# A change to a kernel

A Trainium2 kernel in raw Bass. Each change is traced through the code before it is run; then its result is given, and at the end why.

## The inputs

From the reference program:

~~~python
kernel_name = 'mk_adaln_attn_ffn_d2_seqx_r8_e5ac83'
~~~

The reference program's inputs, by name, type and shape:

~~~text
x: float32 [8, 128, 512]
itok_B_1_14: int32 [8]
itok_B_3_7: int32 [8]
itok_B_9_3973: int32 [8]
itok_Bx16_0_63: int32 [8, 16]
itok_B_207_1644: int32 [8]
L0_cond_weight: float32 [16, 512, 512]
L0_attn_Wq: float32 [512, 512]
L0_attn_Wk: float32 [512, 512]
L0_attn_Wv: float32 [512, 512]
L0_attn_Wo: float32 [512, 512]
L0_cond2_A: float32 [8, 512, 16]
L0_cond2_B: float32 [8, 16, 512]
L0_ffn_A_w: float32 [512, 512]
L0_ffn_B_w: float32 [512, 512]
L0_ffn_Wq_w: float32 [16, 512]
L0_ffn_keys: float32 [64, 16]
L1_cond_conv_w: float32 [1, 1, 5]
L1_attn_w_qkv: float32 [512, 6144]
L1_attn_w_o: float32 [4096, 512]
L1_cond2_Wq: float32 [4096, 512]
L1_cond2_Wk: float32 [1024, 512]
L1_cond2_Wv: float32 [1024, 512]
L1_cond2_Wo: float32 [512, 4096]
L1_cond2_q_norm_w: float32 [128]
L1_cond2_k_norm_w: float32 [128]
L1_cond2_k_cache: float32 [64, 32, 8, 128]
L1_cond2_v_cache: float32 [64, 32, 8, 128]
L1_ffn_gamma: float32 [512]
L1_ffn_beta: float32 [512]
L1_ffn_w1: float32 [512, 512]
L1_ffn_b1: float32 [512]
L1_ffn_w3: float32 [512, 512]
L1_ffn_b3: float32 [512]
~~~

## The kernel

This version passes the check below. Parts that the changes do not touch are left out, as marked.

~~~python
from contextlib import ExitStack
import numpy as np
import concourse.bass as bass
from concourse import mybir
ALU = mybir.AluOpType
ACT = mybir.ActivationFunctionType
AX = mybir.AxisListType.X
F32 = mybir.dt.float32
F32R = mybir.dt.float32r
BF16 = mybir.dt.bfloat16
I32 = mybir.dt.int32
P = 128
B = 8
D = 512
# ... lines 15 to 44 left out
NKEPT, NCONST0 = (max(b for _, b in _cols.values()) for _cols in (CONST_COLS, CONST0_COLS))
# ... lines 46 to 81 left out
    def link(self, ins, after=None):
# ... lines 83 to 93 left out
def build(nc, T):
    ctx = ExitStack()
    with ctx:
# ... lines 97 to 101 left out
        def bank(k, n=512, a=0):
            return PS[:, k, a:a + n]
        consts = sb("consts", [P, NKEPT])
        x_res = sb("x_res", [P, B, D])
        identb = sb("identb", [P, P], BF16)
# ... lines 107 to 256 left out
        def pe_layer0(pe, turn_gated, project_q_head, project_kv1, turn_k1, scores1, turn_probs1, weigh1, project_out1):
# ... lines 258 to 300 left out
            def scores(b, u):
# ... lines 302 to 322 left out
                for c in range(4):
                    for r in range(4):
                        rows = slice(32 * r, 32 * r + 32)
                        pe.matmul(heads(PS[32 * c:32 * c + 32, r, :], 4), identb[rows, rows],
# ... lines 327 to 569 left out
        def dve_layer0(dve, lo_of_gated, lo_of_weights1, lo_of_v1, softmax_max1, normalise1, lo_of_probs1, lo_of_o1, add1):
# ... lines 571 to 656 left out
            def masks():
# ... lines 658 to 664 left out
                dve.tensor_copy(identb[:], ident).then_inc(s_msk, 1)
# ... lines 666 to 1025 left out
        s_chp = sem("pool_chain")
# ... lines 1027 to 1153 left out
        s_dr, s_act, s_gelu = sem("linear1_read"), sem("gelu_input"), sem("gelu")
        s_ev, s_dq, s_fin = sem("linear2_scaled"), sem("linear2_dequantised"), sem("sequence_done")
        s_root, s_ctr = sem("row_roots"), sem("rows_centred")
        s_var, s_ln, s_fi = sem("variances"), sem("rows_normalised"), sem("quant_inputs_loaded")
        def hbank(k, half=0):
            return bank(k).bitcast(BF16)[:, half * D:(half + 1) * D]
        def sp_attentions(sp):
# ... lines 1161 to 1207 left out
            sp.dma_start(wT16.rearrange("p w t n -> p (w t n)"),
                         wT_kept.rearrange("p w t n -> p (w t n)")).then_inc(s_fi, 16)
            sp.dma_start(wrow.rearrange("p w n -> p (w n)"), step_kept.partition_broadcast(P)).then_inc(s_fi, 16)
            sp.wait_ge(a2_wol, GH * G)
            for w, (bias, ln) in enumerate((("b1", "gamma"), ("b3", "beta"))):
                sp.dma_start(lnrow[:, w, :], T[ln].partition_broadcast(P)).then_inc(s_fi, 16)
                sp.dma_start(brow[:, w, :], T[bias].partition_broadcast(P)).then_inc(s_fi, 16)
        wT16 = area(0, KT * D).bitcast(BF16).rearrange("p (w t n) -> p w t n", w=2, t=KT)
# ... lines 1216 to 1241 left out
        def pe_attentions(pe):
# ... lines 1243 to 1367 left out
            def turn_unit(n):
                pe.wait_ge(s_hq, n + 1)
                wait(pe, s_hTc, n)
                for k in range(KT):
                    mm = pe.transpose(hbank(7)[:, k * P:(k + 1) * P], unit_q16[n % 2][:, k * P:(k + 1) * P], identb[:])
# ... lines 1373 to 1480 left out
                for j, (a, e) in enumerate(PARTS):
                    mm = pe.matmul(bank(6), v[a], prT2[e][:, n % 3, :, :].rearrange("p h n -> p (h n)"),
                                   start=(c == 0 and j == 0), stop=(c == CHUNKS and j == 2))
                mm.then_inc(a2_pv, 1)
            def project_out(i):
                pe.wait_ge(a2_ol, i + 1)
                pe.wait_ge(a2_wol, GH * (i // B + 1))
                wait(pe, a2_acc, i)
                if i + 1 < ITEMS:
                    pe.wait_ge(a2_max, 4 * (i + 1) + 4)
                for h in range(GH):
                    for j, (a, c) in enumerate(PARTS):
                        mm = pe.matmul(bank(0), o2[a][:, h, :], w_out[c][:, h, :],
                                       start=(h == 0 and j == 0), stop=(h == GH - 1 and j == 2))
                mm.then_inc(a2_out, 1)
            def step(i):
                scores(i)
                if i + 1 < ITEMS:
                    project_kv(i + 1)
                    turn_cached_k(i + 1)
                if i >= 1:
                    project_out(i - 1)
                else:
                    project_out1(ITEMS - 1)
                if i + ITEMS - FROM_X < B:
                    turn_x(i + ITEMS - FROM_X)
                turn_probs(i, 0)
                turn_probs(i, 1)
                more = i + 2 < ITEMS
                if more:
                    project_q(i + 2, (0, 1))
                if i + 1 < ITEMS:
                    turn_q(i + 1)
                weigh(i, 0)
                turn_probs(i, 2)
                if more:
                    project_q(i + 2, (2,))
                weigh(i, 1)
                if i + 1 < ITEMS:
                    turn_k(i + 1)
                turn_probs(i, 3)
                turn_probs(i, 4)
                b = i - LAST
                if b >= 4:
                    turn_hidden(b - 4, 1, i)
                if more:
                    project_q(i + 2, (3,))
                if b >= 2:
                    turn_hidden(b - 2, 0, i)
                weigh(i, 2)
                if b >= 2:
                    linear(b - 2, 0, 0, i)
                if b >= 4:
                    linear(b - 4, 1, 2, i)
                weigh(i, 3)
                weigh(i, 4)
            def turn_hidden(b, w, i=None, bk=3):
                n = NTH[b, w]
                pe.wait_ge(s_hq, n + 1)
                if i is not None and i + 1 < ITEMS:
                    pe.wait_ge(a2_kcl, i + 2)
                else:
                    pe.wait_ge(a2_max, 4 * ITEMS)
                if i is None:
                    pe.wait_ge(s_hTc, NTH[b - 1, w] + 1)
                    if b == B - 1 and w == 0:
                        pe.wait_ge(a2_acc, ITEMS)
                    elif b == B - 1:
                        pe.wait_ge(s_dr, B - 1)
                for k in range(KT):
                    mm = pe.transpose(hbank(bk, w)[:, k * P:(k + 1) * P], h16[w][:, k * P:(k + 1) * P], identb[:])
                mm.then_inc(s_hT, 1)
            def linear(b, w, bk, i=None):
                pe.wait_ge(s_hTc, NTH[b, w] + 1)
                pe.wait_ge(s_fi, 16 * 6)
                if i is not None and w == 0:
                    pe.wait_ge(a2_acc, i)
                elif i is not None and i + 1 < ITEMS:
                    pe.wait_ge(a2_kTl, i + 2)
                for k in range(KT):
# ... lines 1561 to 1566 stand in the diff
                turn_hidden(6, 0, bk=1)
# ... lines 1568 to 1579 stand in the diff
                step1(i)
            for i in range(ITEMS):
                step(i)
            quantised_end()
        def dve_attentions(dve):
            ch = Chain(dve, s_ch2)
            hh = HD // 2
            def lo_of_gated(b):
                dve.wait_ge(a1_xh, b + 1)
                dve.tensor_tensor(x_lo[:, :, b, :], heads(bank(X_BANK[b]), KT), x_hi[:, :, b, :],
                                  ALU.subtract).then_inc(a1_xl, 1)
            def lo_of_weights1(g, part):
                if (g, part) == (1, 0):
                    dve.wait_ge(a1_wl, QPARTS)
                dve.wait_ge(a1_wh, QPARTS * g + part + 1)
                a, b = (part * P, part * P + P) if part < GH else (GH * HD, QKV)
                dve.tensor_tensor(w_qkv[1][:, :, a:b], stage_qkv[:, :, a:b], w_qkv[0][:, :, a:b],
                                  ALU.subtract).then_inc(a1_wl, 1)
            def lo_of_out_weights1(g, h):
                if (g, h) == (1, 0):
                    dve.wait_ge(a1_wol, GH)
                dve.wait_ge(a1_woh, GH * g + h + 1)
                dve.tensor_tensor(w_out[1][:, h, :], stage_out[:, h, :], w_out[0][:, h, :],
                                  ALU.subtract).then_inc(a1_wol, 1)
            def add_alibi1(i):
                g = i // B
                dve.wait_ge(s_alibi, 16 * (g * GH // ALIBI_PART + 1))
                dve.wait_ge(a1_sc, i + 1)
                ch.mark(dve.tensor_tensor(heads(pr1(i), GH), heads(bank(0), GH), alibi[:, g * GH:(g + 1) * GH, :],
                                          ALU.add))
            def row_max1(i):
                dve.wait_ge(ch.sem, ch.n)
                dve.tensor_reduce(nm1, heads(pr1(i), GH), AX, ALU.min).then_inc(a1_max, 1)
            def softmax_max1(i):
                add_alibi1(i)
                row_max1(i)
            def normalise1(i):
                dve.wait_ge(a1_ex, i + 1)
                ch.link(dve.reciprocal(ri1, rs1))
                dve.tensor_tensor(heads(pr1(i), GH), heads(pr1(i), GH), ri1.unsqueeze(2).broadcast_to([P, GH, P]),
                                  ALU.mult).then_inc(a1_n, 1)
            def add1(i):
                dve.wait_ge(a1_out, i + 1)
                dve.tensor_tensor(x_res[:, i % B, :], bank(0 if i == ITEMS - 1 else 5), x_res[:, i % B, :],
                                  ALU.add).then_inc(a1_acc, 1)
            def lo_of_v1(n):
                dve.wait_ge(a1_kvc, 2 * n + 2)
                dve.tensor_tensor(vo2[1][:, n % 2, :], bank(2, P, P), vo2[0][:, n % 2, :], ALU.subtract).then_inc(a1_vl, 1)
            def lo_of_probs1(i):
                dve.wait_ge(a1_pTh, i + 1)
                dve.tensor_tensor(prT2[1][:, i % 2, :, :].rearrange("p h n -> p (h n)"), bank(4),
                                  prT2[0][:, i % 2, :, :].rearrange("p h n -> p (h n)"), ALU.subtract).then_inc(a1_pTl, 1)
            def lo_of_o1(i):
                dve.wait_ge(a1_oh, i + 1)
                dve.tensor_tensor(o2[1][:].rearrange("p h n -> p (h n)"), bank(6),
                                  o2[0][:].rearrange("p h n -> p (h n)"), ALU.subtract).then_inc(a1_ol, 1)
            def step1(i):
                g, b = group_of(i)
                if i not in AHEAD:
                    softmax_max1(i)
                if i in UNIT_ITEM:
                    unit_steps(UNIT_ITEM.index(i))
                if i - 1 in UNIT_ITEM:
                    quantise_unit(UNIT_ITEM.index(i - 1))
                if i == ITEMS - 5:
                    lo_of_weights(0, 0)
                    lo_of_weights(0, 1)
                if i == ITEMS - 4:
                    lo_of_weights(0, 2)
                if i == ITEMS - 3:
                    lo_of_weights(0, 3)
                if i == ITEMS - 2:
                    dve.wait_ge(s_rope, 1)
                    spread_q(0)
                normalise1(i)
                if b == B - 2 and g < G - 1:
                    lo_of_weights1(g + 1, GH)
                if i >= FROM_X:
                    lo_of_x(i - FROM_X)
                if i == ITEMS - 2:
# ... lines 1660 to 1801 left out
            def step(i):
# ... lines 1803 to 1806 left out
                if q >= 4:
                    hidden_steps(q - 4, 1)
                if q >= 2:
                    hidden_steps(q - 2, 0)
# ... lines 1811 to 1854 left out
                        lo_of_out_weights(g, h)
                if new_weights:
                    lo_of_weights(g + 1, 4)
                if b == B - 3 and g < G - 1:
                    for part in range(3):
                        lo_of_weights(g + 1, part)
                if q >= 1:
                    centre(q - 1)
                    scale_rows(q - 1)
                if q >= 2:
                    dequantise1(q - 2, 0)
            def variance(b):
                if b == 0:
                    dve.wait_ge(a2_kv, LAST + 2)
                    ch.mark(dve.memset(magic[:, 0:1], MAGIC))
                    ch.mark(dve.memset(magic[:, 1:2], -MAGIC))
                dve.wait_ge(a2_acc, LAST + b + 1)
                ch.link(dve.bn_stats(stats[:, b, :], acc2[:, b, :]))
                ch.link(dve.bn_aggr(mv[:, b, :], stats[:, b, :]))
                dve.tensor_scalar(qvar[:, b:b + 1], mv[:, b, 1:2], EPS_LN, None, ALU.add).then_inc(s_var, 1)
            def centre(b):
                dve.wait_ge(s_var, b + 1)
                if b == 0:
                    dve.wait_ge(s_fi, 16 * 6)
                dve.scalar_tensor_tensor(out=acc2[:, b, :], in0=acc2[:, b, :], scalar=mv[:, b, 0:1], in1=lnrow[:, 0, :],
                                         op0=ALU.subtract, op1=ALU.mult).then_inc(s_ctr, 1)
            def hidden_steps(b, w):
                n = NTH[b, w] - UNITS_Q
                if w == 0:
                    dve.wait_ge(s_ln, b + 1)
                else:
                    dve.wait_ge(s_gelu, b + 1)
                row_steps(qstep[:, n:n + 1], qinv[:, n:n + 1], acc2[:, b, :])
            def to_steps(b, w):
                dve.wait_ge(s_qa, NTH[b, w] - UNITS_Q + 1)
                if b:
                    dve.wait_ge(s_hT, NTH[b - 1, w] + 1)
                dve.tensor_scalar(h16[w], acc2[:, b, :], MAGIC, None, ALU.subtract).then_inc(s_hq, 1)
            def quantise_hidden(b, w):
                n = NTH[b, w] - UNITS_Q
                dve.wait_ge(s_qs, NTH[b, w] + 1)
                ch.link(dve.tensor_scalar(acc2[:, b, :], acc2[:, b, :], qinv[:, n:n + 1], MAGIC, ALU.mult, ALU.add))
                dve.wait_ge(s_hT, NTH[b - 1, w] + 1)
                dve.wait_ge(s_hq, NTH[b, w])
                dve.tensor_scalar(h16[w], acc2[:, b, :], MAGIC, None, ALU.subtract).then_inc(s_hq, 1)
            def dequantise1(b, bk):
                n = NTH[b, 0] - UNITS_Q
                dve.wait_ge(s_lin[0], b + 1)
                dve.wait_ge(s_fi, 16 * 6)
                if b == B - 1:
                    dve.wait_ge(s_dr, b)
                dve.scalar_tensor_tensor(out=acc2[:, b, :], in0=bank(bk), scalar=qstep[:, n:n + 1], in1=wrow[:, 0, :],
                                         op0=ALU.mult, op1=ALU.mult).then_inc(s_dr, 1)
                if b == B - 1:
                    dve.wait_ge(s_act, b)
                    dve.wait_ge(s_dr, b + 1)
                    dve.tensor_tensor(acc2[:, b, :], acc2[:, b, :], brow[:, 0, :], ALU.add).then_inc(s_act, 1)
            def scale_rows(b):
                dve.wait_ge(s_root, b + 1)
                dve.wait_ge(s_ctr, b + 1)
                dve.scalar_tensor_tensor(out=acc2[:, b, :], in0=acc2[:, b, :], scalar=qrstd[:, b:b + 1],
                                         in1=lnrow[:, 1, :], op0=ALU.mult, op1=ALU.add).then_inc(s_ln, 1)
            def dequantise2(b, bk):
                n = NTH[b, 1] - UNITS_Q
                dve.wait_ge(s_lin[1], b + 1)
                dve.wait_ge(s_root, B)
                ch.link(dve.scalar_tensor_tensor(out=acc2[:, b, :], in0=bank(bk), scalar=qstep[:, n:n + 1],
                                                 in1=wrow[:, 1, :], op0=ALU.mult, op1=ALU.mult))
                dve.tensor_tensor(x_res[:, b, :], acc2[:, b, :], x_res[:, b, :], ALU.add).then_inc(s_fin, 1)
            def add_hidden(b):
                dve.wait_ge(s_dq, b + 1)
                dve.tensor_tensor(x_res[:, b, :], acc2[:, b, :], x_res[:, b, :], ALU.add).then_inc(s_fin, 1)
            def quantised_end():
                hidden_steps(4, 1)
                lo_of_o(ITEMS - 1)
                hidden_steps(6, 0)
                to_steps(4, 1)
                to_steps(6, 0)
                hidden_steps(5, 1)
                add_hidden(3)
# ... lines 1935 to 1948 stand in the diff
                dequantise2(6, 5)
                dequantise2(7, 7)
            dve_layer0(dve, lo_of_gated, lo_of_weights1, lo_of_v1, softmax_max1, normalise1, lo_of_probs1, lo_of_o1, add1)
            for i in range(GH, ITEMS):
                step1(i)
            dve.wait_ge(s_rope, 1)
            dve.wait_ge(a2_mask, 2 * B)
            for i in range(ITEMS):
                step(i)
            quantised_end()
        def act_attentions(act):
            def gate(b):
                act.wait_ge(s_g8, b + 1)
                if b == 0:
                    act.wait_ge(s_rot, 2 * B)
                    act.wait_ge(s_ang, 2)
                wait(act, a1_xT, b - 1)
                act.activation(hb[:, b % 2, :], x_res[:, b, :], ACT.Copy, scale=gate8[:, b:b + 1]).then_inc(a1_g, 1)
            def hi_of_gated(b):
                act.wait_ge(a1_xT, b + 1)
                act.activation(x_hi[:, :, b, :], heads(bank(X_BANK[b]), KT), ACT.Copy).then_inc(a1_xh, 1)
            def hi_of_weights1(g, part):
                act.wait_ge(a1_w, 16 * (g + 1))
                a, b = (part * P, part * P + P) if part < GH else (GH * HD, QKV)
                if g == 0:
                    act.wait_ge(s_qkv, 3 * B if part == GH else 3 * B - 2)
                elif part < GH:
                    act.wait_ge(a1_q, B * g - GH + part + 1)
                else:
                    act.wait_ge(a1_kv, B * g)
                act.activation(w_qkv[0][:, :, a:b], stage_qkv[:, :, a:b], ACT.Copy).then_inc(a1_wh, 1)
            def hi_of_out_weights1(g, h):
                act.wait_ge(a1_wo, 16 * (g + 1))
                if g:
                    act.wait_ge(a1_out, B * g)
                else:
                    act.wait_ge(s_out, B)
                act.activation(w_out[0][:, h, :], stage_out[:, h, :], ACT.Copy).then_inc(a1_woh, 1)
            def q_head_copy(n):
                u, r = unit_of(n)
                act.wait_ge(a1_q, n + 1)
                wait(act, a1_sc, GH * (u - 1))
                act.activation(qT1[u % 2][:, r, :, :].rearrange("p b n -> p (b n)"),
                               bank(HEAD_BANK[n] if n < 2 * GH else 1), ACT.Copy).then_inc(a1_qc, 1)
            def kv_copies1(n):
                act.wait_ge(a1_kv, n + 1)
                act.activation(kn1[:, n % 2, :], bank(2, P), ACT.Copy).then_inc(a1_kvc, 1)
                act.activation(vo2[0][:, n % 2, :], bank(2, P, P), ACT.Copy).then_inc(a1_kvc, 1)
            def kT_copy1(n):
                act.wait_ge(a1_kT, n + 1)
                act.activation(kT1[:, n % 2, :], bank(3, P), ACT.Copy, scale=-float(HD) ** -0.5).then_inc(a1_kTc, 1)
            def exps1(i):
                act.wait_ge(a1_max, i + 1)
                for h in range(GH):
                    op = act.activation(pr1(i)[:, h * P:(h + 1) * P], pr1(i)[:, h * P:(h + 1) * P], ACT.Exp,
                                        bias=nm1[:, h:h + 1], scale=-1.0, accum_out=rs1[:, h:h + 1])
                op.then_inc(a1_ex, 1)
            def hi_of_probs1(i):
                act.wait_ge(a1_pT, i + 1)
                act.activation(prT2[0][:, i % 2, :, :].rearrange("p h n -> p (h n)"), bank(4), ACT.Copy).then_inc(a1_pTh, 1)
            def hi_of_o1(i):
                act.wait_ge(a1_pv, i + 1)
                wait(act, a1_out, i)
                act.activation(o2[0][:].rearrange("p h n -> p (h n)"), bank(6), ACT.Copy).then_inc(a1_oh, 1)
            def step1(i):
                g, b = group_of(i)
                if i == ITEMS - 5:
                    hi_of_weights(0, 0)
                    hi_of_weights(0, 1)
                if i == ITEMS - 4:
                    hi_of_weights(0, 2)
                if i == ITEMS - 3:
                    hi_of_weights(0, 3)
                if i == ITEMS - 1:
                    k_squares(0)
                exps1(i)
                if i >= FROM_X:
                    hi_of_x(i - FROM_X)
                if i + 1 < ITEMS:
                    kv_copies1(i + 1)
# ... lines 2029 to 2137 left out
            def step(i):
# ... lines 2139 to 2144 left out
                q = i - LAST
                if q >= 4:
                    scale_hidden(q - 4, 1)
                for h in range(GH):
                    exp(i, h)
                if more:
                    k_squares(i + 1)
                    hi_of_own_v(i + 1)
                normalise(i, 2)
                normalise(i, 3)
                if q >= 2:
                    scale_hidden(q - 2, 0)
                if more:
                    hi_of_cached_k(i + 1)
                if i + ITEMS - FROM_X < B:
                    hi_of_x(i + ITEMS - FROM_X)
                hi_of_probs(i, 0)
                hi_of_probs(i, 1)
                if more:
                    hi_of_q(i + 1)
                if new_out:
                    hi_of_out_weights(g, 0)
                hi_of_probs(i, 2)
                if new_out:
                    hi_of_out_weights(g, 1)
                if new_weights:
                    hi_of_weights(g + 1, 3)
                if more:
                    hi_of_own_k(i + 1)
                hi_of_probs(i, 3)
                hi_of_probs(i, 4)
                if new_out:
                    hi_of_out_weights(g, 2)
                    hi_of_out_weights(g, 3)
                if new_weights:
                    hi_of_weights(g + 1, 4)
                if b == B - 3 and g < G - 1:
                    for part in range(3):
                        hi_of_weights(g + 1, part)
                if q >= 4:
                    hidden_copy(q - 4, 1, upto=NTH[q - 2, 0] + 1)
                if q >= 2:
                    hidden_copy(q - 2, 0)
                if q >= 3:
                    gelu(q - 3)
                if after:
                    q_squares(i + 2)
                if q >= 4:
                    scale_linear2(q - 4, 2)
                if q >= 3 and more:
                    act.activation(idle, qinv[:, 0:1], ACT.Exp)
            def scale_hidden(b, w):
                n = NTH[b, w] - UNITS_Q
                act.wait_ge(s_qs, NTH[b, w] + 1)
                act.activation(acc2[:, b, :], acc2[:, b, :], ACT.Identity, bias=magic[:, 0:1],
                               scale=qinv[:, n:n + 1]).then_inc(s_qa, 1)
            def to_bf16_6():
                b, w = 6, 1
                act.wait_ge(s_qa, NTH[7, 0] - UNITS_Q + 1)
                act.wait_ge(s_hT, NTH[b - 1, w] + 1)
                act.wait_ge(s_hq, NTH[b, w])
                act.activation(h16[w], acc2[:, b, :], ACT.Identity, bias=magic[:, 1:2]).then_inc(s_hq, 1)
            def hidden_copy(b, w, bk=3, upto=0):
                act.wait_ge(s_hT, max(NTH[b, w] + 1, upto))
                if b:
                    act.wait_ge(s_lin[w], b)
                act.activation(hT16[w], hbank(bk, w), ACT.Copy).then_inc(s_hTc, 1)
            def gelu(b):
                act.wait_ge(s_act, b + 1)
                act.activation(acc2[:, b, :], acc2[:, b, :], ACT.Gelu).then_inc(s_gelu, 1)
            def scale_linear2(b, bk):
                n = NTH[b, 1] - UNITS_Q
                act.wait_ge(s_lin[1], b + 1)
                act.activation(acc2[:, b, :], bank(bk), ACT.Copy, scale=qstep[:, n:n + 1]).then_inc(s_ev, 1)
            def quantised_end():
                hi_of_o(ITEMS - 1)
                scale_hidden(4, 1)
                scale_hidden(6, 0)
                gelu(5)
                hidden_copy(4, 1)
# ... lines 2225 to 2236 stand in the diff
            for i in range(GH, ITEMS):
                step1(i)
            for i in range(ITEMS):
                step(i)
            quantised_end()
        def pool_paged(pool):
            ch = Chain(pool, s_chp, counted["pool"])
            def load_keys(n):
                g, b = group_of(n)
                wait(pool, a2_kcT, n)
                for c in range(CHUNKS):
                    pool.indirect_dma_start(out=kcache[:, c, :], out_offset=None, in_=T["kcache"],
                                            in_offset=bass.IndirectOffsetOnAxis(ap=rows[:, g, b, c:c + 1], axis=0)
                                            ).then_inc(a2_kg, 16)
            def load_values(n, cs=range(CHUNKS)):
                g, b = group_of(n)
                wait(pool, a2_vcl, n)
                for c in cs:
                    pool.indirect_dma_start(out=vcache[:, c, :], out_offset=None, in_=T["vcache"],
                                            in_offset=bass.IndirectOffsetOnAxis(ap=rows[:, g, b, c:c + 1], axis=0)
                                            ).then_inc(a2_vg, 16)
            def lo_of_cached_v(n):
                pool.wait_ge(a2_vch, n + 1)
                pool.tensor_tensor(vc2[1][:].rearrange("p c d -> p (c d)"), vcache[:].rearrange("p c d -> p (c d)"),
                                   vc2[0][:].rearrange("p c d -> p (c d)"), ALU.subtract).then_inc(a2_vcl, 1)
            def factors(n):
                pool.wait_ge(a2_sqq, n + 1)
                pool.wait_ge(a2_sqk, n + 1)
                wait(pool, a2_kr, n)
                ch.link(pool.tensor_tensor(rtm[:, 0:5], ssq[:, 0:5], halves[:, 0:5], ALU.add))
                pool.tensor_tensor(rs5[:, 0:5], rtm[:, 0:5], halves[:, 8:13], ALU.pow).then_inc(a2_root, 1)
            def root(b):
                pool.wait_ge(s_var, b + 1)
                pool.tensor_tensor(qrstd[:, b:b + 1], qvar[:, b:b + 1], halves[:, 8:9], ALU.pow).then_inc(s_root, 1)
            def add_bias1(b):
                pool.wait_ge(s_dr, b + 1)
                pool.tensor_tensor(acc2[:, b, :], acc2[:, b, :], brow[:, 0, :], ALU.add).then_inc(s_act, 1)
            def bias_residual(b):
                if b == 0:
                    pool.wait_ge(s_fi, 16 * 6)
                ch.mark(pool.tensor_tensor(x_res[:, b, :], x_res[:, b, :], brow[:, 1, :], ALU.add))
            def dequantise2(b):
                rows = acc2[:, b, :]
                pool.wait_ge(s_ev, b + 1)
                pool.tensor_tensor(rows, rows, wrow[:, 1, :], ALU.mult).then_inc(s_dq, 1)
            pool.wait_ge(a1_acc, ITEMS - B)
            load_keys(0)
            pool.wait_ge(a1_sc, ITEMS)
            load_values(0, (0, 1))
            factors(0)
            load_values(0, (2, 3))
            load_keys(1)
            for i in range(ITEMS):
                lo_of_cached_v(i)
                if i + 1 < ITEMS:
                    load_values(i + 1)
                    factors(i + 1)
                if i + 2 < ITEMS:
                    load_keys(i + 2)
                q = i - LAST
                if q >= 1:
                    root(q - 1)
                if q >= 2:
# ... lines 2300 to 2308 stand in the diff
            for b in range(0, B):
                sp.wait_ge(s_fin, b + 1)
                sp.dma_start(T["out"][bass.ds(b, 1), :, :].rearrange("b s d -> s b d"),
                             x_res[:, bass.ds(b, 1), :]).then_inc(s_store, 16)
            sp.wait_ge(s_store, 16 * B)
        block = ctx.enter_context(nc.Block())
        @block.sync
        def _(sp):
            sp_layer0(sp)
            sp_attentions(sp)
            sp_store(sp)
        @block.tensor
        def _(pe):
            pe_attentions(pe)
        @block.vector
        def _(dve):
            dve_attentions(dve)
        @block.scalar
        def _(act):
            act_attentions(act)
        @block.gpsimd
        def _(pool):
            pool_tables(pool)
            pool_masks(pool)
            pool_paged(pool)
def kernel(**inputs):
    import concourse.bacc as bacc
    from concourse.bass_utils import run_bass_kernel_spmd
    arrays = layout({k: np.asarray(v) for k, v in inputs.items()})
    nc = bacc.Bacc("TRN2", target_bir_lowering=False, num_devices=1)
    T = {k: nc.dram_tensor(f"in_{k}", a.shape, mybir.dt.from_np(a.dtype), kind="ExternalInput").ap()
         for k, a in arrays.items()}
    T["out"] = nc.dram_tensor("out_x", (B, P, D), F32, kind="ExternalOutput").ap()
    build(nc, T)
    r = run_bass_kernel_spmd(nc, [{f"in_{k}": a for k, a in arrays.items()}], core_ids=[0])
    return r.results[0]["out_x"]
def layout(a):
    c = np.ascontiguousarray
    tiles = lambda w: w.reshape(KT, P, -1)
    def grouped(q, k, v):
        q, k, v = q.reshape(KT, P, G, GH * HD), k.reshape(KT, P, G, HD), v.reshape(KT, P, G, HD)
        return c(np.concatenate([q, k, v], 3).transpose(2, 1, 0, 3))
    wqkv = a["L1_attn_w_qkv"]
    nq, nk = G * GH * HD, G * HD
    out = {
        "consts": shape_constants(),
        "alibi": alibi_constants(),
        "x": a["x"],
        "xT": c(a["x"].transpose(0, 2, 1)),
        "ids1": a["itok_B_1_14"],
        "ids2": a["itok_B_3_7"],
        "gate_len": a["itok_B_9_3973"],
        "cache_len": a["itok_B_207_1644"],
        "pages": c(a["itok_Bx16_0_63"].reshape(B, CHUNKS, 4).transpose(2, 0, 1).reshape(4, B * CHUNKS)),
        "wcT": c(a["L0_cond_weight"].transpose(0, 2, 1)),
        "wq0": c(a["L0_attn_Wq"].T), "wk0": c(a["L0_attn_Wk"].T), "wv0": c(a["L0_attn_Wv"].T),
        "wo0": c(a["L0_attn_Wo"].T),
        "loraA": c(a["L0_cond2_A"].transpose(1, 0, 2).reshape(D, NAD * R0)),
        "loraB": c(a["L0_cond2_B"].transpose(2, 0, 1).reshape(D, NAD * R0)),
        "ffnA": c(a["L0_ffn_A_w"].T), "ffnB": c(a["L0_ffn_B_w"].T),
        "routerq": a["L0_ffn_Wq_w"], "routerk": c(a["L0_ffn_keys"].T),
        "conv": a["L1_cond_conv_w"].reshape(TAPS),
        "wqkv1": grouped(wqkv[:, :nq], wqkv[:, nq:nq + nk], wqkv[:, nq + nk:]),
        "wo1": c(a["L1_attn_w_o"].reshape(G, GH, P, D).transpose(0, 2, 1, 3)),
        "wqkv2": grouped(a["L1_cond2_Wq"].T, a["L1_cond2_Wk"].T, a["L1_cond2_Wv"].T),
        "wo2": c(a["L1_cond2_Wo"].T.reshape(G, GH, P, D).transpose(0, 2, 1, 3)),
        "qnorm": a["L1_cond2_q_norm_w"], "knorm": a["L1_cond2_k_norm_w"],
        "kcache": a["L1_cond2_k_cache"].reshape(-1, HD), "vcache": a["L1_cond2_v_cache"].reshape(-1, HD),
        "gamma": a["L1_ffn_gamma"], "beta": a["L1_ffn_beta"],
        "w1": a["L1_ffn_w1"], "b1": a["L1_ffn_b1"], "w3": a["L1_ffn_w3"], "b3": a["L1_ffn_b3"],
    }
    return out
~~~

## The check

Each version is built for the chip and then run in the instruction-level simulator with its race detector on. The run must end, and the outputs must be finite and agree with the reference within bounds. A version can fail by a data race, a semaphore race, a deadlock, NaN or inf, wrong values, a read of memory that it has not written, or a refusal by the build. The simulator fills memory that was never written with NaN and refuses most reads of bytes that still belong to an earlier tile. The race detector takes semaphore waits and drains, with what follows from them, as order. Queue order serves between TensorE's matmuls and transposes, except in the row-tile case below; on another engine it does not order a compute instruction's write after an earlier compute instruction's read, whatever the distance. It also counts as data races, when nothing orders them, two engines on one PSUM bank and 32-partition quadrant, reads included; two matmuls from different row tiles of one tiling mode into one bank and quadrant; and two Pool instructions in which different Q7 cores both read or both write the same 16 partitions, the cores being counted from each operand's start partition. A wait on an engine's compute instruction covers its earlier compute instructions. Most reads of SBUF or PSUM bytes last written under another tensor's name are refused, padding included.

## Change 1, to the kernel above

~~~diff
--- before.py
+++ after.py
@@ -1561,6 +1561,9 @@
                     mm = pe.matmul(bank(bk), hT16[w][:, k * P:(k + 1) * P], wT16[:, w, k, :],
                                    start=(k == 0), stop=(k == KT - 1))
                 mm.then_inc(s_lin[w], 1)
+            def stay_warm(n):
+                for _ in range(n):
+                    pe.matmul(bank(6), identb[:], wT16[:, 0, 0, :], start=True, stop=True)
             def quantised_end():
                 project_out(ITEMS - 1)
                 turn_hidden(4, 1)
@@ -1568,12 +1571,19 @@
                 linear(6, 0, 7)
                 linear(4, 1, 2)
                 turn_hidden(5, 1)
+                stay_warm(2)
                 linear(5, 1, 4)
+                stay_warm(4)
                 turn_hidden(7, 0, bk=1)
+                stay_warm(2)
                 linear(7, 0, 0)
+                stay_warm(5)
                 turn_hidden(6, 1)
+                stay_warm(2)
                 linear(6, 1, 5)
+                stay_warm(4)
                 turn_hidden(7, 1)
+                stay_warm(2)
                 linear(7, 1, 7)
             pe_layer0(pe, turn_gated, project_q_head, project_kv1, turn_k1, scores1, turn_probs1, weigh1, project_out1)
             for i in range(GH, ITEMS):
@@ -1935,14 +1945,14 @@
                 add(ITEMS - 1)
                 variance(7)
                 to_steps(5, 1)
+                dequantise1(6, 7)
                 centre(7)
                 scale_rows(7)
                 hidden_steps(7, 0)
                 quantise_hidden(7, 0)
-                dequantise1(6, 7)
+                hidden_steps(6, 1)
                 dequantise2(4, 2)
                 dequantise1(7, 0)
-                hidden_steps(6, 1)
                 hidden_steps(7, 1)
                 quantise_hidden(7, 1)
                 dequantise2(5, 4)
@@ -2225,12 +2235,12 @@
                 hidden_copy(6, 0, 1)
                 scale_hidden(5, 1)
                 hidden_copy(5, 1)
+                gelu(6)
                 hidden_copy(7, 0, 1)
-                gelu(6)
-                gelu(7)
                 scale_hidden(6, 1)
                 to_bf16_6()
                 hidden_copy(6, 1)
+                gelu(7)
                 hidden_copy(7, 1)
             act_layer0(act, gate, hi_of_gated, hi_of_weights1, hi_of_out_weights1, kv_copies1, q_head_copy, kT_copy1, exps1,
                        hi_of_probs1, hi_of_o1)
@@ -2300,9 +2310,12 @@
                     add_bias1(q - 2)
                 if q >= 4:
                     dequantise2(q - 4)
-                if q >= 1:
+                if q == 1:
+                    bias_residual(7)
+                if 1 <= q < 7:
                     bias_residual(q - 1)
-            bias_residual(7)
+                if q == 6:
+                    bias_residual(6)
             root(7)
             add_bias1(6)
         def sp_store(sp):
~~~

### Trace

1. The diff, hunk by hunk.
- PE: a new `stay_warm(n)` issues n matmuls into `bank(6)` from `identb` and `wT16[:, 0, 0, :]`, with no semaphore. Seven calls sit between the turns and linears of `quantised_end`.
- DVE `quantised_end`: `dequantise1(6, 7)` moves ahead of `centre(7)`, and `hidden_steps(6, 1)` moves ahead of `dequantise2(4, 2)`. Touched: banks 7, 2 and 0, `acc2`, `s_dr`, `s_qs`.
- ACT `quantised_end`: `gelu(6)` moves before `hidden_copy(7, 0, 1)`, and `gelu(7)` moves after `hidden_copy(6, 1)`. Touched: `s_gelu`, `s_hTc`.
- Pool: `bias_residual(7)` moves from after the loop to q == 1, ahead of `bias_residual(0)`. `bias_residual(6)` moves from q == 7 to q == 6. Touched: `x_res`, `brow[:, 1, :]`.

2. `stay_warm` operands. `identb` is [128,128] bf16 and `wT16[:, 0, 0, :]` is [128,512] bf16, so the output is [128,512] fp32, which is 2 KiB, one bank. The Trainium skill allows a matmul output of up to one bank. Who writes `wT16` before this? The DMA counted in `s_fi`, and `linear(6, 0, 7)` executes `pe.wait_ge(s_fi, 16 * 6)` earlier on PE than the first `stay_warm(2)`. `identb` was already used by earlier transposes. The operands are good.

3. Does anyone still read bank 6? Its printed readers are `hi_of_o1` and `lo_of_o1`; layer 2's pair for the `weigh` output is left out. `project_out(ITEMS - 1)` opens with `pe.wait_ge(a2_ol, i + 1)`, hence `a2_ol` >= ITEMS, which takes the last lo part. The lo part needs the hi part to form its difference; the body of layer 2's `lo_of_o` is left out, but it is the producer of `a2_ol`. The tail reads banks 7, 2, 4, 0 and 5 in the dequantisations, and 3 and 1 in the hidden copies. Bank 6 is not among them. Back-to-back writes by PE at the same full-array tile are ordered by the queue. The last `weigh` group in bank 6 closed with `stop=True`, and each warm matmul has `start=True, stop=True`, so no group is disturbed.

4. DVE order. The `hidden_steps` order before was (4,1), (6,0), (5,1), (7,0), (6,1), (7,1). After the change it is the same, so `s_qs` counts still match the PE turn order. `dequantise1(6, 7)` waits for `s_lin[0]` >= 7, which is `linear(6, 0, 7)`. That needs `hidden_copy(6, 0, 1)` on ACT, which stands before `scale_hidden(5, 1)`, whose `s_qa` `to_steps(5, 1)` has already awaited. No cycle there. `centre(7)` writes `acc2[:, 7, :]` and `dequantise1(6, 7)` writes `acc2[:, 6, :]`, so they are disjoint.

5. Cycle through the gelus? `gelu(6)` needs `s_act` >= 7, which is Pool's `add_bias1(6)`. That needs `s_dr` >= 7 (`dequantise1(6, 7)`, now early) and comes after `root(7)`, which needs `s_var` >= 8 from `variance(7)`, earlier still on DVE. So `gelu(6)` runs before DVE's `hidden_steps(6, 1)`, which waits for `s_gelu` >= 7. `hidden_copy(7, 0, 1)` then needs `turn_hidden(7, 0, bk=1)`, fed by `quantise_hidden(7, 0)`, which stands before `hidden_steps(6, 1)` on DVE. `dequantise1(7, 0)` needs `linear(7, 0, 0)`, fed by that copy. `scale_hidden(6, 1)`, `to_bf16_6` and `hidden_copy(6, 1)` follow from `hidden_steps(6, 1)`. `gelu(7)` needs `s_act` >= 8 from `dequantise1(7, 0)`, and only then does `hidden_steps(7, 1)` proceed. The chain runs forward to the end.

6. Pool loop, which batches are biased. q=1: 7, then 0. q=2: 1. q=5: 4. q=6: 5, then 6. q=7: none. Each batch occurs once. `dequantise2(6, 5)` and `dequantise2(7, 7)` on DVE wait `s_root` >= B, and `root(7)` follows all biases on Pool, so the `x_res` sums are covered.

7. Does early use of `x_res[:, 7, :]` collide? At q=1 `root(0)` waits `s_var` >= 1, whose producer on DVE comes after `a2_acc` >= LAST + 1 and hence after the layer-1 `add1` writes and the early `turn_x`. Whether layer 2's `add` reads `x_res` is in left-out lines; that is not guessed at.

8. Does early use of `brow[:, 1, :]` have its wait? The function reads:
`if b == 0: pool.wait_ge(s_fi, 16 * 6)`
Previously batch 0 was the first call, so the wait preceded every read of `brow`. Now the first call is `bias_residual(7)`, with b = 7, so the wait is skipped. `bias_residual(0)` executes the wait only afterwards, and that cannot cover the earlier read. The writer is `sp.dma_start(brow[:, w, :], T[bias].partition_broadcast(P)).then_inc(s_fi, 16)` with w = 1, the fifth or sixth of the six, issued only after `a2_wol` reaches GH * G.

9. Is there another path from `s_fi` to Pool by then? Pool in iteration LAST + 1 waits on:
- `a2_vch`, `a2_vcl`, `a2_sqq`, `a2_sqk`, `a2_kr`, `a2_kcT`, which count attention work;
- `s_var` >= 1 through `root(0)`.

`variance(0)` waits `a2_kv` and `a2_acc`, not `s_fi`. The DVE wait on `s_fi` is in `centre(0)`, which itself waits `s_var` >= 1 and so comes after `variance(0)`. `scale_rows(0)` further needs Pool's `root(0)`. `add_bias1(0)`, which could bring order through `s_dr`, starts only at q = 2. PE's `linear` with its `s_fi` wait also starts at b - 2, one item later. ACT's printed step has no `s_fi` wait.

10. The issue gate does not help: `a2_wol` orders only the DMA's start, while the Trainium skill says data has landed only once the full completion increment has arrived. Pool's read of `brow[:, 1, :]` is therefore unordered with the DMA write. Some attention code is left out, but the explicit b == 0 waits in `centre` and `bias_residual` show where this order was made.

11. Weighing: the warm matmuls, the gelu moves and the DVE moves close. The Pool move puts a read of `brow` ahead of its only wait. It may well read good bytes in time, so NaN is less sure than the detector's report. The forecast is a data race on `brow[:, 1, :]` between the sync-queue DMA and `bias_residual(7)`.

Verdict before the run: it fails with a data race (chance of passing: 6 in 100).

### Result

The version failed with a data race.

~~~text
RaceCondition: Single-core race (core 0)
READ(arena) without proper synchronization with prior op WRITE(arena) that updates quant_inputs_loaded to 96, but this READ only waited on quant_inputs_loaded >= 0. The prior op is SDMA packets on HWDGE queue of SP (qSPDynamicHW) engines 0,1,2,3,4,5,6,7,8,9,10,11,12,13,14,15 (#96 on engine 0).
Prior Instruction I-312 :  SP DMACopy out=[dt.float32@arena_set+3584:[[30560, 128], [1, 512]]] in=[dt.float32@in_b3_set:[[0, 128], [1, 512]]] queue=qSPDynamicHW mode=Copy oob_is_err=True cce_op=AluOpType.bypass single_packet=False ant_dge_precooked=True  update:S[quant_inputs_loaded]+=16
Current Instruction I-30228 :  PL TensorTensor out=[dt.float32@x_res_set+3584:[[4096, 128], [1, 512]]] in=[dt.float32@x_res_set+3584:[[4096, 128], [1, 512]], dt.float32@arena_set+3584:[[30560, 128], [1, 512]]] op=AluOpType.add  update:S[pool_chain]++1
~~~

## Trying a fix

Step 8 found it. Prior I-312 is the `b3` DMA into `brow[:, 1, :]`, raising `quant_inputs_loaded` (`s_fi`) to 96; current I-30228 is `bias_residual(7)`, having waited on >= 0. The wait belongs to whichever call comes first, now batch `B - 1`.

~~~diff
--- before.py
+++ after.py
@@ -2283,5 +2283,5 @@
                 pool.tensor_tensor(acc2[:, b, :], acc2[:, b, :], brow[:, 0, :], ALU.add).then_inc(s_act, 1)
             def bias_residual(b):
-                if b == 0:
+                if b == B - 1:
                     pool.wait_ge(s_fi, 16 * 6)
                 ch.mark(pool.tensor_tensor(x_res[:, b, :], x_res[:, b, :], brow[:, 1, :], ALU.add))
~~~

Pool waits for all 96 before its first read of `brow[:, 1, :]`, and later Pool reads follow that wait. It stands in the same iteration, q == 1, as the old one, so no new deadlock is expected. The remaining risk is a hidden second race: a left-out layer 2 `add` might touch `x_res` of batch 7 or 6 after the early bias. The separate accumulator `acc2` makes that unlikely. Chance of passing: 88 in 100.

The patched version passed the check.

The run confirms that `if b == B - 1:` gives `bias_residual(7)` its wait before the first Pool read of `brow[:, 1, :]`; the patched version was not run on a chip. The patch cures the fault and keeps every part of the change. The wait stays at q == 1, where it stood before. The forecast's view of layer 2's `add` rests on left-out lines.

## Why change 1 failed

The deciding rule is the Trainium skill's: DMA data has landed only once the full completion increment has arrived. Before the change, batch 0 was the first to be biased, so its wait under `if b == 0:` stood ahead of every Pool read of `brow[:, 1, :]`. A chip has no such order in the failing version either, and could add stale bytes to batch 7.

The trace in hindsight. Step 8 decided it, and steps 9 and 10 rightly found no other path from `s_fi` in the printed lines.

Step 9 speaks of the DVE wait on `s_fi` as if there were one. `dequantise1` holds another, but DVE reaches it only after `centre(0)`, so the finding stands.

Steps 3, 7 and 9 leaned on left-out lines; steps 3 and 7 said so there, and step 10 said it after step 9. The race report settles step 9. The patched version keeps all the other edits together, and the check found no fault in them, including the doubt in step 7.

To carry over. When calls of a helper are reordered and the helper holds a wait under a test such as `if b == 0:`, check that the call which is now first still comes after that wait, or after another that gives the same order, before it uses what the wait protects.
